# A change to a kernel

A Trainium2 kernel in Tile for eight cores. Each change is traced through the code before it is run; then its result is given, and at the end why.

## The reference

~~~python
import numpy as np
import jax
import jax.numpy as jnp
def _softmax(x, axis=-1):
    return jax.nn.softmax(x, axis=axis)
def _gelu(x):
    return jax.nn.gelu(x, approximate=True)
def _silu(x):
    return jax.nn.silu(x)
def _sigmoid(x):
    return jax.nn.sigmoid(x)
def _layernorm(x, axis=-1, eps=1e-05):
    m = jnp.mean(x, axis=axis, keepdims=True)
    v = jnp.var(x, axis=axis, keepdims=True)
    return (x - m) / jnp.sqrt(v + eps)
def _scatter_add(tgt, idx, src, axis=0):
    return tgt.at[idx].add(src)
def _segment_sum(src, seg, n):
    return jax.ops.segment_sum(src, seg, n)
kernel_name = 'mk_seq_preln_d1_jaxref_r8_d3fe8d'
def setup_float32(seed: int=0):
    np.random.seed(seed)
    _w = jnp.asarray
    def _L0_attn_setup():
        import jax, jax.numpy as jnp
        import numpy as np
        H = 8
        LN_EPS = 1e-05
        key = jax.random.key(0)
        ks = jax.random.split(key, 4)
        B, S, D = (4, 256, 128)
        x = jax.random.normal(ks[0], (B, S, D), dtype=jnp.float32)
        sc = 1.0 / np.sqrt(D)
        Wq = jax.random.normal(ks[1], (D, D), dtype=jnp.float32) * sc
        Wk = jax.random.normal(ks[2], (D, D), dtype=jnp.float32) * sc
        Wv = jax.random.normal(ks[3], (D, D * H), dtype=jnp.float32) * sc
        return {'x': x, 'Wq': Wq, 'bq': jnp.zeros((D,), jnp.float32), 'Wk': Wk, 'bk': jnp.zeros((D,), jnp.float32), 'Wv': Wv, 'bv': jnp.zeros((D * H,), jnp.float32), 'gamma': jnp.ones((D,), jnp.float32), 'beta': jnp.zeros((D,), jnp.float32)}
    _L0_attn_in = _L0_attn_setup()
    def _L0_ffn_setup():
        import jax, jax.numpy as jnp
        import numpy as np
        NUM_EXPERTS = 8
        TOP_K = 2
        D_MODEL = 128
        D_HID = 512
        BATCH, SEQ = (2, 256)
        key = jax.random.key(0)
        ks = jax.random.split(key, 5)
        s = 0.02
        return {'x': jax.random.normal(ks[0], (BATCH, SEQ, D_MODEL), dtype=jnp.float32), 'Wg': jax.random.normal(ks[1], (D_MODEL, NUM_EXPERTS), dtype=jnp.float32) * s, 'bg': jnp.zeros((NUM_EXPERTS,), dtype=jnp.float32), 'W0': jax.random.normal(ks[2], (NUM_EXPERTS, D_MODEL, D_HID), dtype=jnp.float32) * s, 'b0': jnp.zeros((NUM_EXPERTS, D_HID), dtype=jnp.float32), 'W1': jax.random.normal(ks[3], (NUM_EXPERTS, D_MODEL, D_HID), dtype=jnp.float32) * s, 'b1': jnp.zeros((NUM_EXPERTS, D_HID), dtype=jnp.float32), 'W2': jax.random.normal(ks[4], (NUM_EXPERTS, D_HID, D_MODEL), dtype=jnp.float32) * s, 'b2': jnp.zeros((NUM_EXPERTS, D_MODEL), dtype=jnp.float32)}
    _L0_ffn_in = _L0_ffn_setup()
    _d = {'L0_attn_x': _L0_attn_in['x'], 'L0_attn_Wq': _L0_attn_in['Wq'], 'L0_attn_bq': _L0_attn_in['bq'], 'L0_attn_Wk': _L0_attn_in['Wk'], 'L0_attn_bk': _L0_attn_in['bk'], 'L0_attn_Wv': _L0_attn_in['Wv'], 'L0_attn_bv': _L0_attn_in['bv'], 'L0_attn_gamma': _L0_attn_in['gamma'], 'L0_attn_beta': _L0_attn_in['beta'], 'L0_ffn_Wg': _L0_ffn_in['Wg'], 'L0_ffn_bg': _L0_ffn_in['bg'], 'L0_ffn_W0': _L0_ffn_in['W0'], 'L0_ffn_b0': _L0_ffn_in['b0'], 'L0_ffn_W1': _L0_ffn_in['W1'], 'L0_ffn_b1': _L0_ffn_in['b1'], 'L0_ffn_W2': _L0_ffn_in['W2'], 'L0_ffn_b2': _L0_ffn_in['b2']}
    _x0 = _d['L0_attn_x']
    _d['L0_attn_x'] = jax.random.normal(jax.random.fold_in(jax.random.key(0), 1), (2, 2048, 128), dtype=_x0.dtype)
    del _x0
    return _d
def reference_float32(L0_attn_x, L0_attn_Wq, L0_attn_bq, L0_attn_Wk, L0_attn_bk, L0_attn_Wv, L0_attn_bv, L0_attn_gamma, L0_attn_beta, L0_ffn_Wg, L0_ffn_bg, L0_ffn_W0, L0_ffn_b0, L0_ffn_W1, L0_ffn_b1, L0_ffn_W2, L0_ffn_b2):
    def _L0_attn_ref(x, Wq, bq, Wk, bk, Wv, bv, gamma, beta):
        import jax, jax.numpy as jnp
        import numpy as np
        H = 8
        LN_EPS = 1e-05
        B, S, D = x.shape
        dk = D // H
        mu = jnp.mean(x, axis=-1, keepdims=True)
        var = jnp.mean(jnp.square(x - mu), axis=-1, keepdims=True)
        xn = (x - mu) * jax.lax.rsqrt(var + LN_EPS) * gamma + beta
        q = (xn @ Wq + bq).reshape(B, S, H, dk).transpose(0, 2, 1, 3)
        k = (xn @ Wk + bk).reshape(B, S, H, dk).transpose(0, 2, 1, 3)
        v = (xn @ Wv + bv).reshape(B, S, H, D).transpose(0, 2, 1, 3)
        scores = jnp.einsum('bhsd,bhtd->bhst', q, k) / jnp.sqrt(jnp.asarray(dk, x.dtype))
        p = jax.nn.softmax(scores, axis=-1)
        att = jnp.einsum('bhst,bhtd->bhsd', p, v)
        out = att.reshape(S, B, D, H).sum(axis=-1).reshape(B, S, D)
        return out
    def _L0_ffn_ref(x, Wg, bg, W0, b0, W1, b1, W2, b2):
        import jax, jax.numpy as jnp
        import numpy as np
        NUM_EXPERTS = 8
        TOP_K = 2
        D_MODEL = 128
        D_HID = 512
        BATCH, SEQ = (2, 256)
        n, s, d = x.shape
        gate_logits = x @ Wg + bg
        top_vals, top_idx = jax.lax.top_k(gate_logits, TOP_K)
        w = jax.nn.softmax(top_vals, axis=-1)
        combine = jnp.sum(jax.nn.one_hot(top_idx, NUM_EXPERTS, dtype=x.dtype) * w[..., None], axis=-2)
        xf = x.reshape(n * s, d)
        h = jnp.einsum('td,edh->eth', xf, W0) + b0[:, None, :]
        g = jax.nn.silu(jnp.einsum('td,edh->eth', xf, W1) + b1[:, None, :])
        y = jnp.einsum('eth,ehd->etd', h * g, W2) + b2[:, None, :]
        out = jnp.einsum('te,etd->td', combine.reshape(n * s, NUM_EXPERTS), y)
        return out.reshape(n, s, d)
    x = L0_attn_x
    x = x + _L0_attn_ref(_layernorm(x, axis=-1), L0_attn_Wq, L0_attn_bq, L0_attn_Wk, L0_attn_bk, L0_attn_Wv, L0_attn_bv, L0_attn_gamma, L0_attn_beta)
    x = x + _L0_ffn_ref(_layernorm(x, axis=-1), L0_ffn_Wg, L0_ffn_bg, L0_ffn_W0, L0_ffn_b0, L0_ffn_W1, L0_ffn_b1, L0_ffn_W2, L0_ffn_b2)
    return x
_drawn_inputs = setup_float32
def setup_float32(seed=0):
    import zlib
    import numpy as np
    out = dict(_drawn_inputs(seed))
    spreads = {'L0_attn_bq': (0.0, 0.1),
     'L0_attn_bk': (0.0, 2.0),
     'L0_attn_bv': (0.0, 0.1),
     'L0_attn_gamma': (1.0, 0.2),
     'L0_attn_beta': (0.0, 0.1),
     'L0_ffn_bg': (0.0, 0.1),
     'L0_ffn_b0': (0.0, 0.8),
     'L0_ffn_b1': (0.0, 0.8),
     'L0_ffn_b2': (0.0, 0.493)}
    factors = {'L0_ffn_W0': 6.904, 'L0_ffn_W1': 6.964, 'L0_ffn_W2': 6.312}
    for name, (base, spread) in spreads.items():
        noise = np.random.default_rng([zlib.crc32(name.encode()), seed]).standard_normal(out[name].shape)
        drawn = base * np.exp(spread * noise) if base else spread * noise
        out[name] = jnp.asarray(drawn.astype(out[name].dtype))
    for name, factor in factors.items():
        out[name] = (out[name] * factor).astype(out[name].dtype)
    return out
def setup_inputs():
    return {k: jnp.asarray(v).astype(jnp.bfloat16) for k, v in setup_float32(0).items()}
def reference(**inputs):
    out = reference_float32(**{k: v.astype(jnp.float32) for k, v in inputs.items()})
    return jax.tree.map(lambda v: v.astype(jnp.bfloat16), out)
~~~

## The kernel

This version passes the check below.

~~~python
import numpy as np
import concourse.bass as bass
import concourse.tile as tile
from concourse import mybir
from concourse.masks import make_identity
F32 = mybir.dt.float32
BF16 = mybir.dt.bfloat16
F16 = mybir.dt.float16
U32 = mybir.dt.uint32
AF = mybir.ActivationFunctionType
OP = mybir.AluOpType
AX = mybir.AxisListType
EPS = 1e-5
SHIFT = 7.0
def input_shard_spec():
    hp = ("core_b", "hbm")
    return {
        "L0_attn_x": ("core_a", None, None),
        "L0_attn_Wq": (None, hp),
        "L0_attn_bq": (hp,),
        "L0_attn_Wk": (None, hp),
        "L0_attn_bk": (hp,),
        "L0_attn_Wv": (None, hp),
        "L0_attn_bv": (hp,),
    }
def kernel(tc, ins, outs):
    nc = tc.nc
    x = ins["L0_attn_x"]
    out = outs[0]
    pe, dve, act, pool, sp = nc.tensor, nc.vector, nc.scalar, nc.gpsimd, nc.sync
    import contextlib
    with contextlib.ExitStack() as st:
        cst = st.enter_context(tc.sbuf_pool(name="cst", bufs=1))
        wrk = st.enter_context(tc.sbuf_pool(name="wrk", bufs=2))
        slw = st.enter_context(tc.sbuf_pool(name="slw", bufs=1))
        ppool = st.enter_context(tc.sbuf_pool(name="pp", bufs=8))
        psS = st.enter_context(tc.psum_pool(name="psS", bufs=2))
        psP = st.enter_context(tc.psum_pool(name="psP", bufs=1))
        xt = cst.tile([128, 16, 128], BF16, name="xt")
        xsrc = x[0].rearrange("(p n) d -> p n d", n=16)
        wk = cst.tile([128, 32], BF16, name="wk")
        wq = cst.tile([128, 32], BF16, name="wq")
        wv = cst.tile([128, 256], BF16, name="wv")
        gba = cst.tile([128, 1], BF16, name="gba")
        gbb = cst.tile([128, 1], BF16, name="gbb")
        bqr = cst.tile([1, 32], BF16, name="bqr")
        bvr = cst.tile([8, 32], BF16, name="bvr")
        xr = cst.tile([128, 2, 2, 128], BF16, name="xr")
        sp.dma_start(out=xt[:, 0:4, :], in_=xsrc[:, 0:4, :])
        sp.dma_start(out=gba[:], in_=ins["L0_attn_gamma"][:].rearrange("(p o) -> p o", o=1))
        sp.dma_start(out=wk[:], in_=ins["L0_attn_Wk"][:, :])
        sp.dma_start(out=wq[:], in_=ins["L0_attn_Wq"][:, :])
        sp.dma_start(out=xt[:, 4:8, :], in_=xsrc[:, 4:8, :])
        sp.dma_start(out=gbb[:], in_=ins["L0_attn_beta"][:].rearrange("(p o) -> p o", o=1))
        sp.dma_start(out=bqr[:], in_=ins["L0_attn_bq"][:].rearrange("(o c) -> o c", o=1))
        sp.dma_start(out=wv[:], in_=ins["L0_attn_Wv"][:, :])
        sp.dma_start(out=xt[:, 8:12, :], in_=xsrc[:, 8:12, :])
        sp.dma_start(out=xt[:, 12:16, :], in_=xsrc[:, 12:16, :])
        sp.dma_start(out=bvr[:], in_=ins["L0_attn_bv"][:].rearrange("(c k) -> k c", k=8))
        pid = sp.partition_id()
        xrows = x[0][bass.ds((pid % 4) * 512, 512), :]
        w1s = cst.tile([128, 8, 512], BF16, name="w1s")
        w0s = cst.tile([128, 8, 512], BF16, name="w0s")
        w2s = cst.tile([128, 8, 4, 128], BF16, name="w2s")
        w1b = cst.tile([128, 8, 512], BF16, name="w1b")
        w0b = cst.tile([128, 8, 512], BF16, name="w0b")
        W0, W1, W2 = ins["L0_ffn_W0"], ins["L0_ffn_W1"], ins["L0_ffn_W2"]
        wg = cst.tile([128, 8], BF16, name="wg")
        wgb = cst.tile([128, 8], BF16, name="wgb")
        b2 = cst.tile([8, 128], BF16, name="b2")
        for k in range(2):
            es = slice(4 * k, 4 * k + 4)
            for ws, wb, W in ((w1s, w1b, W1), (w0s, w0b, W0)):
                sp.dma_start(out=ws[0:127, es], in_=W[es, 0:127, :].rearrange("e d h -> d e h"))
                sp.dma_start(out=wb[0:127, es], in_=W[es, 127:128, :].rearrange("e o h -> o e h").broadcast_to([127, 4, 512]))
            if k == 0:
                sp.dma_start(out=w1s[127:128, :, :], in_=ins["L0_ffn_b1"][:, :].unsqueeze(0))
                sp.dma_start(out=w0s[127:128, :, :], in_=ins["L0_ffn_b0"][:, :].unsqueeze(0))
                sp.dma_start(out=xr[:], in_=xrows.rearrange("(h p u) d -> p h u d", h=2, u=2))
                sp.dma_start(out=wg[0:127], in_=ins["L0_ffn_Wg"][0:127, :])
                dve.memset(wgb[:], 0.0)
                sp.dma_start(out=wgb[0:127], in_=ins["L0_ffn_Wg"][127:128, :].broadcast_to([127, 8]))
                sp.dma_start(out=wg[127:128], in_=ins["L0_ffn_bg"][:].unsqueeze(0))
                sp.dma_start(out=b2[:], in_=ins["L0_ffn_b2"][:, :])
        for k in range(2):
            es = slice(4 * k, 4 * k + 4)
            sp.dma_start(out=w2s[:, es], in_=W2[es, :, :].rearrange("e (j p) d -> p e j d", p=128))
        scr = cst.tile([128, 1], F32, name="scr")
        zz = cst.tile([128, 512], BF16, name="zz")
        idb = cst.tile([128, 128], BF16, name="idb")
        idf = cst.tile([128, 128], F32, name="idf")
        amat = cst.tile([128, 128], F32, name="amat")
        gw = cst.tile([128, 128], F32, name="gw")
        wvf = cst.tile([128, 32], F32, name="wvf")
        gv = cst.tile([128, 32], F32, name="gv")
        ones1 = cst.tile([8, 128], BF16, name="ones1")
        oneb = cst.tile([1, 1], BF16, name="oneb")
        mhalf = cst.tile([128, 8], F32, name="mhalf")
        ebase = cst.tile([128, 1], F32, name="ebase")
        mone = cst.tile([128, 1], F32, name="mone")
        vall = cst.tile([128, 16, 2, 17], F16, name="vall")
        sgn = cst.tile([128, 2], F32, name="sgn")
        iota = cst.tile([128, 8], F32, name="iota")
        res012 = cst.tile([128, 3, 128], BF16, name="res012")
        res3 = cst.tile([128, 128], BF16, name="res3")
        res = [res012[:, 0], res012[:, 1], res012[:, 2], res3[:]]
        okt = [cst.tile([128, 8], BF16, name=f"okt{k}") for k in range(2)]
        gd1 = cst.tile([128, 8], BF16, name="gd1")
        gd2 = cst.tile([128, 8], BF16, name="gd2")
        onec = cst.tile([128, 1], BF16, name="onec")
        idh = cst.tile([128, 128], F16, name="idh")
        kT = cst.tile([128, 2048], BF16, name="kT")
        qT = [cst.tile([128, 2048], BF16, name=f"qT{h}") for h in range(2)]
        xff = [cst.tile([128, 128], F32, name=f"xff{u}") for u in range(4)]
        ET = mybir.EngineType
        st.enter_context(tc.manual_schedule(engines={ET.PE, ET.Activation, ET.DVE, ET.Pool, ET.SP}))
        dve.memset(idb[:], 0.0)
        pool.affine_select(out=idb[:], in_=idb[:], compare_op=OP.not_equal, fill=1.0, base=0, pattern=[[-1, 128]], channel_multiplier=1)
        dve.memset(scr[:], 1.0)
        act.activation(scr[:], scr[:], AF.Exp)
        dve.memset(zz[:], 0.0)
        def warm(n, tag):
            wm = psP.tile([128, 512], F32, name="wm", tag=tag)
            for _ in range(n):
                pe.matmul(wm[:], zz[:, 0:128], zz[:], start=True, stop=True)
        warm(2, "y")
        warm(2, "h")
        dve.memset(gw[:, 32:96], 0.0)
        dve.tensor_copy(idf[:], idb[:])
        dve.tensor_scalar(amat[:], idf[:], 1.0 / 128.0, None, OP.subtract)
        KPAD = float(np.array([0x3F803F80], dtype=np.uint32).view(np.float32)[0])
        assert -4.0 * SHIFT / 32.0 == -0.875
        QPAD = float(np.array([0xBF60BF60], dtype=np.uint32).view(np.float32)[0])
        def pad(t, c0, c1, v):
            pool.memset(t[96:128, c0 * 512 : c1 * 512].bitcast(F32), v)
        pad(kT, 0, 1, KPAD)
        pad(qT[0], 0, 1, QPAD)
        pool.memset(oneb[:], 1.0)
        pool.memset(mhalf[:], -0.5)
        pool.memset(vall[:], 1.0)
        pool.memset(mone[:], -1.0)
        pool.memset(ones1[:], 1.0)
        pool.memset(ebase[:], 2.718281828459045)
        pad(qT[0], 1, 2, QPAD)
        pad(kT, 1, 4, KPAD)
        for e in range(8):
            pool.memset(iota[:, e : e + 1], float(e))
        for k in range(2):
            pool.memset(sgn[:, k : k + 1], k - 0.5)
        for u in range(4):
            pool.memset(xff[u][:, 127:128], 1.0)
        for u in range(2):
            pool.memset(okt[u][:], 1.0)
        pool.memset(onec[:], 1.0)
        pool.tensor_copy(idh[:], idb[:])
        gbf = cst.tile([128, 2], F32, name="gbf")
        wh = cst.tile([128, 3, 96], BF16, name="wh")
        wvh = cst.tile([128, 32], BF16, name="wvh")
        wvl = cst.tile([128, 32], BF16, name="wvl")
        wr3 = cst.tile([128, 2, 96], BF16, name="wr3")
        bq3 = cst.tile([1, 2, 96], BF16, name="bq3")
        wl = cst.tile([128, 3, 96], BF16, name="wl")
        qb = cst.tile([128, 2], F32, name="qb")
        bvb = cst.tile([128, 32], F32, name="bvb")
        xrb = cst.tile([128, 2, 2, 128], F32, name="xrb")
        xT = cst.tile([128, 2048], BF16, name="xT")
        Rb = cst.tile([96, 2048], F32, name="Rb")
        stt_ = cst.tile([128, 16, 6], F32, name="bnst")
        mv = cst.tile([128, 16, 2], F32, name="mv")
        vv = cst.tile([128, 16], F32, name="vv")
        rr = cst.tile([128, 16], F32, name="rr")
        wps = {}
        def prep_w1():
            dve.tensor_copy(gbf[:, 0:1], gba[:])
            dve.tensor_scalar(gw[:, 0:32], wk[:], gbf[:, 0:1], None, OP.mult)
            dve.tensor_scalar(gw[:, 32:128].rearrange("p (h c) -> p h c", c=48)[:, :, 0:16], wq[:].rearrange("p (h c) -> p h c", h=2), gbf[:, 0:1], None, OP.mult)
            wps["k"] = psP.tile([128, 128], F32, name="wps", tag="pv")
            pe.matmul(wps["k"][:, 0:96], amat[:], gw[:, 0:96], start=True, stop=True)
            rep = wps["k"][:, 0:96].rearrange("p (a c) -> p a c", a=3).unsqueeze(2).broadcast_to([128, 3, 3, 32])
            act.copy(wh[:].rearrange("p a (r c) -> p a r c", r=3), rep)
        def prep_w2():
            rep = wps["k"][:, 0:96].rearrange("p (a c) -> p a c", a=3).unsqueeze(2).broadcast_to([128, 3, 3, 32])
            dve.tensor_tensor(wl[:].rearrange("p a (r c) -> p a r c", r=3), rep, wh[:].rearrange("p a (r c) -> p a r c", r=3), OP.subtract)
        def prep_qb():
            pool.memset(wr3[:], 0.0)
            pool.memset(bq3[:], 0.0)
            for h in range(2):
                hs = slice(h * 16, h * 16 + 16)
                pool.tensor_copy(wr3[:, h].rearrange("p (r c) -> p r c", r=3)[:, :, hs], wq[:, hs].unsqueeze(1).broadcast_to([128, 3, 16]))
                pool.tensor_copy(bq3[:, h].rearrange("p (r c) -> p r c", r=3)[:, :, hs], bqr[:, hs].unsqueeze(1).broadcast_to([1, 3, 16]))
        def qb_mm():
            t = psP.tile([128, 2], F32, name="qbp", tag="pv")
            wps["q"] = t
            for h in range(2):
                pe.matmul(t[0:96, h : h + 1], wr3[:, h, :], gbb[:],
                          start=(h == 0), stop=False, skip_group_check=True)
                pe.matmul(t[0:96, h : h + 1], bq3[:, h, :], oneb[:],
                          start=False, stop=(h == 1), skip_group_check=True)
        def prep_qb2():
            dve.tensor_copy(qb[0:96, :], wps["q"][0:96, :])
        def prep_v():
            dve.tensor_copy(gbf[:, 1:2], gbb[:])
            dve.tensor_reduce(wvf[:], wv[:].rearrange("p (c k) -> p c k", k=8), AX.X, OP.add)
            dve.tensor_scalar(gv[:], wvf[:], gbf[:, 0:1], None, OP.mult)
            t = psP.tile([128, 32], F32, name="wvp", tag="pv")
            wps["v"] = t
            pe.matmul(t[:], amat[:], gv[:], start=True, stop=True)
        def prep_v2():
            t = wps["v"]
            dve.tensor_copy(wvh[:], t[:])
            dve.tensor_tensor(wvl[:], t[:], wvh[:], OP.subtract)
        def prep_bv2():
            t = psP.tile([128, 32], F32, name="bvp", tag="g")
            wps["b"] = t
            pe.matmul(t[:], gbf[:, 1:2].broadcast_to([128, 128]), wvf[:], start=True, stop=False)
            pe.matmul(t[:], ones1[:], bvr[:], start=False, stop=True)
        def prep_bv4():
            dve.tensor_copy(bvb[:], wps["b"][:])
        def prep_bv3():
            for h in range(2):
                pool.tensor_tensor(
                    xrb[:, h].rearrange("p u (a b) -> p (u a) b", b=16), xr[:, h].rearrange("p u (a b) -> p (u a) b", b=16),
                    bvb[:, h * 16 : h * 16 + 16].unsqueeze(1).broadcast_to([128, 16, 16]), OP.add)
        def stats(c, now=True):
            ns = range(4 * c, 4 * c + 4)
            cs = slice(4 * c, 4 * c + 4)
            for n in ns:
                dve.bn_stats(stt_[:, n, :], xt[:, n, :])
            for n in ns:
                dve.bn_aggr(mv[:, n, :], stt_[:, n, :])
            dve.tensor_scalar(vv[:, cs], mv[:, cs, 1], 1.0 + EPS, EPS * EPS, OP.mult, OP.add)
            if now:
                rpow(c)
        def stats_a(c):
            for n in range(4 * c, 4 * c + 4):
                dve.bn_stats(stt_[:, n, :], xt[:, n, :])
        def stats_b(c):
            cs = slice(4 * c, 4 * c + 4)
            for n in range(4 * c, 4 * c + 4):
                dve.bn_aggr(mv[:, n, :], stt_[:, n, :])
            dve.tensor_scalar(vv[:, cs], mv[:, cs, 1], 1.0 + EPS, EPS * EPS, OP.mult, OP.add)
        def rpow(c):
            cs = slice(4 * c, 4 * c + 4)
            pool.tensor_tensor(rr[:, cs], vv[:, cs], mhalf[:, 0:4], OP.pow)
        PT = {}
        def trans(c, eng, tag):
            th = psP.tile([128, 512], BF16, name="th", tag=tag)
            for k in range(4):
                pe.transpose(th[:, k * 128 : k * 128 + 128], xt[:, 4 * c + k, :], idb[:])
            eng(xT[:, c * 512 : c * 512 + 512], th[:])
        def rbc_mm(c, tag="h"):
            rp = psP.tile([128, 512], F32, name="rp", tag=tag)
            PT[("r", c)] = rp
            for k in range(4):
                n = 4 * c + k
                pe.transpose(rp[0:96, k * 128 : k * 128 + 128], rr[:, n : n + 1].broadcast_to([128, 96]), idf[:])
        def rbc_ev(c, eng):
            eng(Rb[:, c * 512 : c * 512 + 512], PT.pop(("r", c))[0:96, :])
        def rbc(c, eng):
            rbc_mm(c)
            rbc_ev(c, eng)
        def proj_mm(j, c, ps):
            sl = slice(c * 512, c * 512 + 512)
            pe.matmul(ps[0:96, :], wh[:, j, :], xT[:, sl], start=True, stop=False)
            pe.matmul(ps[0:96, :], wl[:, j, :], xT[:, sl], start=False, stop=True)
        def proj_tmp(c, ps):
            tmp = wrk.tile([96, 512], F32, name="ptmp", tag="ptmp", bufs=3)
            dve.tensor_tensor(tmp[:], ps[0:96, :], Rb[:, c * 512 : c * 512 + 512], OP.mult)
            return tmp
        def proj_hi(j, c, tmp, eng):
            sl = slice(c * 512, c * 512 + 512)
            if j == 0:
                (act.copy if eng is act else eng.tensor_copy)(kT[0:96, sl], tmp[:])
            elif eng is act:
                act.activation(qT[j - 1][0:96, sl], tmp[:], AF.Identity, bias=qb[0:96, j - 1 : j])
            else:
                eng.tensor_scalar(qT[j - 1][0:96, sl], tmp[:], qb[0:96, j - 1 : j], None, OP.add)
        def proj_lo(j, c, tmp, eng):
            sl = slice(c * 512, c * 512 + 512)
            if j == 0:
                eng.tensor_tensor(kT[64:96, sl], tmp[64:96, :], kT[64:96, sl], OP.subtract)
            else:
                dst = qT[j - 1][32:64, sl]
                eng.scalar_tensor_tensor(dst, tmp[32:64, :], qb[32:64, j - 1 : j], dst, OP.add, OP.subtract)
        def proj_a(j, c, tag):
            ps = psP.tile([128, 512], F32, name="pj", tag=tag)
            proj_mm(j, c, ps)
            PT[(j, c)] = proj_tmp(c, ps)
        def proj_a1(j, c, tag):
            ps = psP.tile([128, 512], F32, name="pj", tag=tag)
            PT[(j, c)] = ps
            pe.matmul(ps[0:96, :], wh[:, j, :], xT[:, c * 512 : c * 512 + 512], start=True, stop=False)
        def proj_a2(j, c):
            ps = PT[(j, c)]
            pe.matmul(ps[0:96, :], wl[:, j, :], xT[:, c * 512 : c * 512 + 512], start=False, stop=True)
            PT[(j, c)] = proj_tmp(c, ps)
        def proj_b(j, c, hi, lo):
            tmp = PT.pop((j, c))
            proj_hi(j, c, tmp, hi)
            proj_lo(j, c, tmp, lo)
        def proj_b1(j, c):
            proj_hi(j, c, PT[(j, c)], dve)
        def proj_b2(j, c):
            proj_lo(j, c, PT[(j, c)], dve)
        def proj_all(j, c, tag, hi, lo):
            ps = psP.tile([128, 512], F32, name="pj", tag=tag)
            proj_mm(j, c, ps)
            tmp = proj_tmp(c, ps)
            proj_hi(j, c, tmp, hi)
            proj_lo(j, c, tmp, lo)
        def vproj(c, tag):
            vp = psP.tile([128, 8, 32], F32, name="vp", tag=tag)
            PT[("v", c)] = vp
            for k in range(8):
                n = 8 * c + k
                tsl = slice(n * 128, n * 128 + 128)
                pe.matmul(vp[:, k, :], xT[:, tsl], wvh[:], start=(k == 0), stop=False, skip_group_check=True)
                pe.matmul(vp[:, k, :], xT[:, tsl], wvl[:], start=False, stop=(k == 7), skip_group_check=True)
        def vproj_b(c):
            cs = slice(8 * c, 8 * c + 8)
            vp = PT.pop(("v", c))
            dve.tensor_tensor(vall[:, cs, :, 0:16], vp[:].rearrange("p k (h c) -> p k h c", h=2),
                              rr[:, cs].unsqueeze(2).unsqueeze(3).broadcast_to([128, 8, 2, 16]), OP.mult)
        wgf = cst.tile([128, 8], F32, name="wgf")
        b2f = cst.tile([8, 128], BF16, name="b2f")
        def prep_expert(e):
            for ws, wb in ((w1s, w1b), (w0s, w0b)):
                pool.tensor_tensor(ws[0:127, e, :], ws[0:127, e, :], wb[0:127, e, :], OP.subtract)
        def prep_gate():
            pool.tensor_tensor(wgf[:], wg[:], wgb[:], OP.subtract)
            pool.tensor_scalar(b2f[:], b2[:], 2.0, None, OP.mult)
        P_ = {}
        S_ = {}
        PV = {}
        ST = {}
        def qk(un, st, keep=0):
            hl, u = un // 2, un % 2
            s = psS.tile([128, 1024], F32, name="S", tag="S")
            if keep:
                pe.matmul(s[:, 0:keep], kT[:, 0:128], qT[0][:, 0:keep], start=True, stop=True)
            for k, (i, c) in enumerate(st):
                o = u * 1024 + c * 512
                pe.matmul(s[:, k * 512 : k * 512 + 512], kT[:, i * 128 : i * 128 + 128], qT[hl][:, o : o + 512], start=True, stop=True)
            S_[(un, tuple(st))] = s
        def ex(un, st):
            s = S_.pop((un, tuple(st)))
            p = ppool.tile([128, 1024], F16, name="p", tag="p")
            act.activation(p[:], s[:], AF.Exp, scale=0.25)
            P_[(un, tuple(st))] = p
        def pvs(un, st, stop=False):
            hl = un // 2
            first = un not in PV
            if first:
                PV[un] = psP.tile([128, 8, 17], F32, name="pvt", tag="pv")
            pv = PV[un]
            p = P_.pop((un, tuple(st)))
            for k, (i, c) in enumerate(st):
                for m in range(4):
                    pe.matmul(pv[:, c * 4 + m, :], p[:, k * 512 + m * 128 : k * 512 + m * 128 + 128], vall[:, i, hl, :],
                              start=(first and k == 0 and m == 0), stop=stop, skip_group_check=True)
        def pre_a(un):
            hl, u = un // 2, un % 2
            pv = PV.pop(un)
            rec = wrk.tile([128, 8], F32, name="rec")
            dve.reciprocal(rec[:], pv[:, :, 16])
            x1 = wrk.tile([128, 128], F32, name="x1")
            x1v = x1[:].rearrange("p (a b) -> p a b", a=8)
            dve.tensor_tensor(x1v, pv[:, :, 0:16], rec[:].unsqueeze(2).broadcast_to([128, 8, 16]), OP.mult)
            ST[un] = dict(x1=x1, rec=rec, silu=un == 3)
        def check(un):
            rec = ST[un]["rec"]
            pool.tensor_scalar(gd1[:], rec[:], 1.6e-5, None, OP.is_gt)
            pool.tensor_scalar(gd2[:], rec[:], 16.0, None, OP.is_lt)
            pool.tensor_tensor(gd1[:], gd1[:], gd2[:], OP.mult)
            pool.tensor_tensor(okt[0][:], okt[0][:], gd1[:], OP.mult)
        FL = {}
        def verdict(k, tag):
            v = psP.tile([1, 8], F32, name="vd", tag=tag)
            pe.matmul(v[:], onec[:], okt[k][:], start=True, stop=True)
            f = cst.tile([1, 1], F32, name=f"vf{k}")
            dve.tensor_reduce(f[:], v[:], AX.X, OP.add)
            fi = cst.tile([1, 1], mybir.dt.int32, name=f"vi{k}")
            dve.tensor_scalar(fi[:], f[:], 1023.5, None, OP.is_lt)
            FL[k] = fi
        def flag(k):
            return nc.values_load_multi_w_load_instructions(FL[k][0:1, 0:1], min_val=0, max_val=1, bass_reorder=False)[1][0]
        def slow_att(un):
            hl, u = un // 2, un % 2
            pv = psP.tile([128, 8, 17], F32, name="pvt", tag="pv")
            PV[un] = pv
            for m in range(8):
                qs = qT[hl][:, u * 1024 + m * 128 : u * 1024 + m * 128 + 128]
                mx = wrk.tile([128, 4], F32, name="mx")
                def score(c):
                    sc = psP.tile([128, 512], F32, name="sc", tag="gh"[c % 2])
                    pe.matmul(sc[:], qs, kT[:, c * 512 : c * 512 + 512], start=True, stop=True)
                    return sc
                for c in range(4):
                    dve.tensor_reduce(mx[:, c : c + 1], score(c)[:], AX.X, OP.max)
                nm = wrk.tile([128, 1], F32, name="nm")
                dve.tensor_reduce(nm[:], mx[:], AX.X, OP.max)
                dve.tensor_scalar(nm[:], nm[:], -0.25, None, OP.mult)
                for c in range(4):
                    p = wrk.tile([128, 512], F16, name="p2")
                    act.activation(p[:], score(c)[:], AF.Exp, scale=0.25, bias=nm[:])
                    pt = psP.tile([128, 512], F16, name="pt", tag="y")
                    for j in range(4):
                        pe.transpose(pt[:, j * 128 : j * 128 + 128], p[:, j * 128 : j * 128 + 128], idh[:])
                    ps = wrk.tile([128, 512], F16, name="ps")
                    dve.tensor_copy(ps[:], pt[:])
                    for j in range(4):
                        i = c * 4 + j
                        pe.matmul(pv[:, m, :], ps[:, j * 128 : j * 128 + 128], vall[:, i, hl, :],
                                  start=(m == 0 and i == 0), stop=(m == 7 and i == 15), skip_group_check=True)
        slow_ = False
        def slow(un):
            nonlocal wrk, slow_
            slow_ = True
            fast, wrk = wrk, slw
            slow_att(un)
            pre_a(un)
            ST[un]["silu"] = True
            pre_a2(un)
            pre_a3(un)
            pre_b(un)
            pre_c(un)
            gate_a(un)
            gate_b(un)
            gate_c(un)
            gate_d(un)
            rs_ = slw.tile([128, 128], BF16, name="rs_")
            ST[un]["res"] = rs_
            for e in range(8):
                ffn_upg(un, e)
                ffn_uph(un, e)
                ffn_nl(un, e)
                ffn_nl2(un, e)
                ffn_down(un, e)
                ffn_acc(un, e)
            pool.tensor_copy(res[un], rs_[:])
            wrk = fast
        def pre_a2(un):
            hl, u = un // 2, un % 2
            x1 = ST[un]["x1"]
            (pool if un in (1, 2) else dve).tensor_tensor(x1[:], x1[:], xrb[:, hl, u, :], OP.add)
        def pre_a3(un):
            x1 = ST[un]["x1"]
            bs = wrk.tile([128, 6], F32, name="bs")
            m2 = wrk.tile([128, 2], F32, name="m2")
            dve.bn_stats(bs[:], x1[:])
            dve.bn_aggr(m2[:], bs[:])
            ve = wrk.tile([128, 1], F32, name="ve")
            (pool if un in (1, 2) else dve).tensor_scalar(ve[:], m2[:, 1:2], EPS, None, OP.add)
            rs = wrk.tile([128, 1], F32, name="rs")
            pool.tensor_tensor(rs[:], ve[:], mhalf[:, 0:1], OP.pow)
            ST[un].update(m2=m2, rs=rs)
        def pre_b(un):
            d = ST[un]
            xn = xff[un]
            (pool if un in (1, 2) else dve).tensor_scalar(xn[:, 0:127], d["x1"][:, 0:127], d["m2"][:, 0:1], d["rs"][:], OP.subtract, OP.mult)
        def pre_c(un, tag="y", between=None):
            d = ST[un]
            xn = xff[un]
            tp = psP.tile([128, 128], F32, name="tp", tag=tag)
            pe.transpose(tp[:], xn[:], idf[:])
            xTb = wrk.tile([128, 128], BF16, name="xTb")
            xTf = wrk.tile([128, 128], F32, name="xTf")
            dve.tensor_copy(xTb[:], tp[:])
            if between:
                between()
            dve.tensor_copy(xTf[:], tp[:])
            d["xTb"], d["xTf"] = xTb, xTf
        def gate_a(un, tag="y"):
            gate_a1(un, tag)
            gate_a2(un)
        def gate_a1(un, tag):
            d = ST[un]
            lg = psP.tile([128, 8], F32, name="lg", tag=tag)
            pe.matmul(lg[:], d["xTf"][:], wgf[:], start=True, stop=True)
            d["lg"] = lg
        def gate_a2(un):
            d = ST[un]
            lg = d["lg"]
            lgs = wrk.tile([128, 8], F32, name="lgs")
            dve.tensor_copy(lgs[:], lg[:])
            m8 = wrk.tile([128, 8], F32, name="m8")
            i8 = wrk.tile([128, 8], U32, name="i8")
            dve.max(m8[:], lgs[:])
            dve.max_index(i8[:], m8[:], lgs[:])
            d["m8"], d["i8"] = m8, i8
        def gate_b(un):
            d = ST[un]
            m8, i8 = d["m8"], d["i8"]
            df = wrk.tile([128, 1], F32, name="df")
            pool.tensor_tensor(df[:], m8[:, 1:2], m8[:, 0:1], OP.subtract)
            e_ = wrk.tile([128, 1], F32, name="ex")
            pool.tensor_tensor(e_[:], ebase[:], df[:], OP.pow)
            idx = wrk.tile([128, 2], F32, name="idx")
            pool.tensor_copy(idx[:], i8[:, 0:2])
            sm = wrk.tile([128, 1], F32, name="sm")
            pool.tensor_scalar(sm[:], e_[:], 1.0, 1.0 if d["silu"] else 2.0, OP.add, OP.mult)
            w1 = wrk.tile([128, 1], F32, name="w1")
            pool.tensor_tensor(w1[:], sm[:], mone[:], OP.pow)
            w2 = wrk.tile([128, 1], F32, name="w2")
            pool.tensor_tensor(w2[:], w1[:], e_[:], OP.mult)
            c1 = wrk.tile([128, 8], F32, name="c1")
            cc = wrk.tile([128, 8], F32, name="cc")
            pool.tensor_scalar(c1[:], iota[:], idx[:, 0:1], w1[:], OP.is_equal, OP.mult)
            pool.tensor_scalar(cc[:], iota[:], idx[:, 1:2], w2[:], OP.is_equal, OP.mult)
            pool.tensor_tensor(cc[:], cc[:], c1[:], OP.add)
            ccb = wrk.tile([128, 8], BF16, name="ccb")
            pool.tensor_copy(ccb[:], cc[:])
            d["cc"], d["ccb"] = cc, ccb
        def gate_b1(un):
            d = ST[un]
            m8 = d["m8"]
            df = wrk.tile([128, 1], F32, name="df")
            dve.tensor_tensor(df[:], m8[:, 1:2], m8[:, 0:1], OP.subtract)
            th = wrk.tile([128, 1], F32, name="thd")
            act.activation(th[:], df[:], AF.Tanh, scale=0.5)
            d["th"] = th
            idx = wrk.tile([128, 2], F32, name="idx")
            dve.tensor_copy(idx[:], d["i8"][:, 0:2])
            oh = wrk.tile([128, 2, 8], F32, name="oh")
            dve.tensor_tensor(oh[:], iota[:].unsqueeze(1).broadcast_to([128, 2, 8]), idx[:].unsqueeze(2).broadcast_to([128, 2, 8]), OP.is_equal)
            d["oh"] = oh
        def gate_b2(un):
            d = ST[un]
            w = wrk.tile([128, 2], F32, name="w12")
            oh = d["oh"]
            dve.tensor_scalar(w[:], sgn[:], d["th"][:], 0.5, OP.mult, OP.add)
            dve.tensor_tensor(oh[:], oh[:], w[:].unsqueeze(2).broadcast_to([128, 2, 8]), OP.mult)
            cc = wrk.tile([128, 8], F32, name="cc")
            dve.tensor_tensor(cc[:], oh[:, 0], oh[:, 1], OP.add)
            ccb = wrk.tile([128, 8], BF16, name="ccb")
            dve.tensor_tensor(ccb[:], oh[:, 0], oh[:, 1], OP.add)
            d["cc"], d["ccb"] = cc, ccb
        def gate_c(un, tag="y"):
            d = ST[un]
            ct = psP.tile([8, 128], BF16, name="ct", tag=tag)
            pe.transpose(ct[:], d["ccb"][:], idb[:])
            cts = wrk.tile([8, 128], BF16, name="cts")
            d["cts"], d["ct"] = cts, ct
            if un != 3 or slow_:
                gate_c2(un)
        def gate_c2(un):
            d = ST[un]
            dve.tensor_copy(d["cts"][:], d["ct"][:])
        def gate_d(un, tag="y"):
            d = ST[un]
            bp = psP.tile([128, 128], F32, name="bp", tag=tag)
            pe.matmul(bp[:], d["cts"][:], (b2 if d["silu"] else b2f)[:], start=True, stop=True)
            d["bp"] = bp
            if un != 3 or slow_:
                gate_d2(un)
        def gate_d2(un):
            d = ST[un]
            dve.tensor_tensor(d["x1"][:], d["x1"][:], d["bp"][:], OP.add)
        def ffn_upg(un, e, big=False):
            d = ST[un]
            if big:
                gh = psS.tile([128, 1024], F32, name="S", tag="S")
                g, h = gh[:, 0:512], gh[:, 512:1024]
            else:
                g = psP.tile([128, 512], F32, name="g", tag="g")[:]
                h = psP.tile([128, 512], F32, name="h", tag="h")[:]
            d[("gh", e)] = (g, h)
            for j in range(4):
                pe.matmul(g[:, j * 128 : j * 128 + 128], w1s[:, e, j * 128 : j * 128 + 128], d["xTb"][:], start=(j == 0), stop=(j == 3), skip_group_check=True)
        def ffn_uph(un, e):
            d = ST[un]
            h = d[("gh", e)][1]
            for j in range(4):
                pe.matmul(h[:, j * 128 : j * 128 + 128], w0s[:, e, j * 128 : j * 128 + 128], d["xTb"][:], start=(j == 0), stop=(j == 3), skip_group_check=True)
        def ffn_nl(un, e):
            d = ST[un]
            g, h = d.pop(("gh", e))
            if d["silu"] or (un == 2 and e >= 6):
                f = 1.0 if d["silu"] else 2.0
                sl = wrk.tile([128, 512], BF16, name="sl", bufs=4)
                act.activation(sl[:], g, AF.Silu)
                if e in (1, 2, 4, 5, 6) or f == 2.0:
                    hc = wrk.tile([128, 512], BF16, name="hc", bufs=4)
                    act.activation(hc[:], h, AF.Copy, scale=f)
                    h = hc[:]
                d[("s", e)] = (sl, h)
            else:
                t = wrk.tile([128, 512], F32, name="t")
                act.activation(t[:], g, AF.Tanh, scale=0.5)
                s = wrk.tile([128, 512], F32, name="s")
                dve.scalar_tensor_tensor(s[:], t[:], 1.0, g, OP.add, OP.mult)
                d[("s", e)] = (s, h)
        def ffn_nl2(un, e):
            d = ST[un]
            s, h = d.pop(("s", e))
            uu = wrk.tile([128, 512], BF16, name="uu", bufs=4)
            dve.tensor_tensor(uu[:], s[:], h, OP.mult)
            d[("u", e)] = uu
        def ffn_down(un, e, tag="y"):
            d = ST[un]
            uu = d.pop(("u", e))
            y = psP.tile([128, 128], F32, name="yt", tag=tag) if tag else psS.tile([128, 1024], F32, name="S", tag="S")[:, 0:128]
            for j in range(4):
                pe.matmul(y[:, :], uu[:, j * 128 : j * 128 + 128], w2s[:, e, j, :], start=(j == 0), stop=(j == 3))
            d[("y", e)] = y
        def ffn_acc(un, e):
            d = ST[un]
            y = d.pop(("y", e))
            acc = d["x1"]
            if e == 7:
                if "res" not in d:
                    d["res"] = res[un]
                acc = d["res"]
            dve.scalar_tensor_tensor(acc if e == 7 and acc is res[un] else acc[:], y[:, :], d["cc"][:, e : e + 1], d["x1"][:], OP.mult, OP.add)
        outr = out[:, :, :].rearrange("b s d -> (b s) d").rearrange("(r h p u) d -> h u p r d", r=8, h=2, u=2)
        outr2 = out[:, :, :].rearrange("b s d -> (b s) d").rearrange("(r h p u) d -> h p r (u d)", r=8, h=2, u=2)[0]
        def send(src, n):
            evt = cst.tile([128, 8, n * 128], BF16, name=f"ev{n}")
            with tc.collective(replica_groups=[list(range(8))], shared_outs=[evt[:]], sems=1) as cc:
                (recv,) = cc.sems
                cc.remote_dma_broadcast_einops(evt[:], src, remote_sem=recv, repeat="R p f -> S p R f")
                cc.wait_inc(recv, 16, acquire=[evt[:]])
            if n == 3:
                sp.dma_start(out=outr2, in_=evt[:, :, 0:256])
                sp.dma_start(out=outr[1, 0], in_=evt[:, :, 256:384])
            else:
                sp.dma_start(out=outr[1, 1], in_=evt[:])
        acp, dcp = act.copy, dve.tensor_copy
        A = [[(0, 0), (1, 0)], [(2, 0), (3, 0)], [(0, 1), (1, 1)], [(2, 1), (3, 1)]]
        F = [[(i, 0), (i, 1)] for i in range(16)]
        trans(0, acp, "g")
        stats(0)
        warm(3, "h")
        prep_w1()
        trans(1, acp, "y")
        prep_qb()
        rbc(0, acp)
        stats(1)
        prep_w2()
        k0 = psS.tile([128, 1024], F32, name="S", tag="S")
        q0 = psS.tile([128, 1024], F32, name="S", tag="S")
        proj_mm(0, 0, k0[:, 0:512])
        proj_mm(1, 0, q0[:, 0:512])
        qb_mm()
        rbc_mm(1)
        warm(4, "y")
        tk = proj_tmp(0, k0[:, 0:512])
        tq = proj_tmp(0, q0[:, 0:512])
        proj_hi(0, 0, tk, act)
        prep_qb2()
        stats_a(2)
        proj_hi(1, 0, tq, act)
        pad(qT[0], 2, 4, QPAD)
        proj_lo(0, 0, tk, pool)
        rbc_ev(1, acp)
        proj_lo(1, 0, tq, dve)
        stats_b(2)
        rpow(2)
        trans(2, acp, "g")
        trans(3, acp, "pv")
        p1 = psP.tile([128, 512], F32, name="pj", tag="y")
        proj_mm(1, 1, p1)
        qk(0, A[0])
        ex(0, A[0])
        p2 = psP.tile([128, 512], F32, name="pj", tag="h")
        proj_mm(0, 1, p2)
        qk(0, A[1])
        tq = proj_tmp(1, p1)
        pad(qT[1], 0, 4, QPAD)
        proj_hi(1, 1, tq, dve)
        tk = proj_tmp(1, p2)
        proj_lo(1, 1, tq, dve)
        rbc_mm(2, "g")
        p1 = psP.tile([128, 512], F32, name="pj", tag="y")
        proj_mm(0, 2, p1)
        rbc_ev(2, acp)
        ex(0, A[1])
        proj_hi(0, 1, tk, dve)
        proj_lo(0, 1, tk, pool)
        qk(0, A[2])
        ex(0, A[2])
        p2 = psP.tile([128, 512], F32, name="pj", tag="h")
        proj_mm(0, 3, p2)
        qk(0, A[3])
        ex(0, A[3])
        stats_a(3)
        stats_b(3)
        rpow(3)
        qk(0, F[4])
        prep_v()
        prep_bv2()
        tk = proj_tmp(2, p1)
        prep_v2()
        prep_bv4()
        proj_hi(0, 2, tk, dve)
        proj_lo(0, 2, tk, pool)
        PT[(0, 3)] = None
        seq = [(un, F[i]) for un in range(4) for i in range(16)]
        seq[0:4] = [(0, st) for st in A]
        ev = {}
        def k3_tmp():
            PT[(0, 3)] = proj_tmp(3, p2)
        def at(g, f, *a):
            ev.setdefault(g, []).append((f, a))
        at(4, rbc_mm, 3, "y")
        at(5, rbc_ev, 3, acp)
        at(5, vproj, 0, "pv")
        at(5, vproj_b, 0)
        at(5, k3_tmp)
        at(5, proj_b, 0, 3, dve, pool)
        at(8, vproj, 1, "h")
        at(8, vproj_b, 1)
        at(8, prep_gate)
        for j, c, g1, g2, g3, tag in ((1, 2, 6, 7, 8, "y"), (2, 0, 9, 10, 11, "g"), (1, 3, 11, 12, 13, "y"),
                                      (2, 1, 13, 14, 15, "h"), (2, 2, 15, 16, 25, "g"), (2, 3, 17, 19, 29, "h")):
            at(g1, proj_a1, j, c, tag)
            at(g2, proj_a2, j, c)
            if c < 2 or j < 2:
                at(g3, proj_b, j, c, dve, dve)
            else:
                at(g3, proj_b1, j, c)
                at(g3 + 2, proj_b2, j, c)
        at(12, prep_bv3)
        for e, g in enumerate((9, 11, 12, 17, 22, 24, 26, 28)):
            at(g, prep_expert, e)
        for un in range(3):
            o = 16 * (un + 1)
            at(o, pre_a, un)
            at(o, pre_a2, un)
            at(o, pre_a3, un)
            at(o, pre_b, un)
            at(o + 3, pre_c, un)
            at(o + 4, gate_a, un)
            at(o + 4, gate_b, un)
            at(o + 10, gate_c, un)
            at(o + 12, gate_d, un)
            for e in range(8):
                at(o + 4 + 2 * e, ffn_upg, un, e)
                at(o + 4 + 2 * e, ffn_uph, un, e)
                at(o + 4 + 2 * e, ffn_nl, un, e)
                at(o + 4 + 2 * e + (e == 7), ffn_nl2, un, e)
                g = o + 7 + 2 * e + (e == 6)
                at(g, ffn_down, un, e)
                at(g, ffn_acc, un, e)
            at(o + 2, check, un)
        order = (gate_c, gate_d, ffn_uph, pre_c, pre_a2, ffn_nl, pre_a3, pre_b, gate_a, gate_b, ffn_nl2, ffn_down, ffn_acc)
        order_b = (ffn_uph, ffn_acc, ffn_nl, gate_a, gate_b, ffn_nl2)
        for g in range(4, 64):
            evs = ev.get(g, [])
            def run(*fs):
                for f, a in evs:
                    if f in fs:
                        f(*a)
            if g == 63:
                evs = [(f, a) for f, a in evs if f is not ffn_acc]
            ex(*seq[g])
            last = g % 16 == 0
            if g % 16 == 4 and g > 16:
                qk(*seq[g + 1])
                run(ffn_upg)
                run(ffn_down)
                pvs(*seq[g - 1])
            else:
                run(ffn_upg)
                if g < 16 or g % 16 == 1:
                    qk(*seq[g + 1])
                for k in {4: (), 5: (), 6: (0, 1), 7: (2, 3), 8: (4, 5), 9: (6, 7), 10: (8, 9)}.get(g, (g - 1,)):
                    pvs(*seq[k], stop=last)
                run(pre_a)
                if 16 <= g < 63 and g % 16 != 1:
                    qk(*seq[g + 1])
            for f in (order_b if g % 16 == 4 and g > 16 else order):
                run(f)
            for f, a in evs:
                if f not in order and f not in (ffn_upg, pre_a):
                    f(*a)
        rest = [x for g in range(64, 80) for x in ev.get(g, [])]
        def rem(f, e):
            for f_, a in rest:
                if f_ is f and a[1] == e:
                    f(*a) if f is not ffn_upg else f(*a, True)
        def wsm(n):
            wm = psP.tile([128, 512], F32, name="wms", tag="pv")
            for _ in range(n):
                pe.matmul(wm[:], zz[:, 0:128], zz[:], start=True, stop=True)
        rem(ffn_upg, 6)
        rem(ffn_uph, 6)
        pvs(*seq[63], stop=True)
        pre_a(3)
        check(3)
        pre_a2(3)
        pre_a3(3)
        rem(ffn_upg, 7)
        rem(ffn_uph, 7)
        ffn_down(2, 5, "h")
        rem(ffn_nl, 6)
        wsm(4)
        rem(ffn_nl, 7)
        rem(ffn_nl2, 6)
        verdict(0, "pv")
        ffn_down(2, 6, None)
        pre_b(3)
        ffn_acc(2, 4)
        rem(ffn_nl2, 7)
        pre_c(3, "pv", lambda: ffn_acc(2, 5))
        fA = flag(0)
        ffn_down(2, 7, "y")
        ffn_acc(2, 6)
        ffn_acc(2, 7)
        yt = ("y", "g", "h")
        with tc.If(fA == 0, preferred_fallthrough_block=True) as cond:
            ffn_upg(3, 0)
            ffn_uph(3, 0)
            ffn_nl(3, 0)
            ffn_upg(3, 1, True)
            ffn_uph(3, 1)
            gate_a1(3, "pv")
            ffn_nl2(3, 0)
            ffn_nl(3, 1)
            gate_a2(3)
            gate_b1(3)
            ffn_upg(3, 2, True)
            ffn_uph(3, 2)
            ffn_nl(3, 2)
            gate_b2(3)
            for e in range(8):
                if e > 0:
                    ffn_nl2(3, e)
                if e + 3 < 8:
                    ffn_upg(3, e + 3, e % 3 != 0)
                    ffn_uph(3, e + 3)
                    ffn_nl(3, e + 3)
                if e == 3:
                    gate_c2(3)
                if e == 4:
                    gate_d2(3)
                if e == 7:
                    ffn_acc(3, 5)
                ffn_down(3, e, ("y", "pv", "y", "pv", "y", "pv", "y", "h")[e])
                if e > 0 and e != 6:
                    ffn_acc(3, e - 1)
                if e == 2:
                    gate_c(3, "pv")
                if e == 3:
                    gate_d(3, "y")
            ffn_acc(3, 7)
        with cond.Else():
            for un in range(4):
                slow(un)
        send(res012[:].rearrange("p u d -> p (u d)"), 3)
        send(res3[:], 1)
~~~

## The check

Each version is built for the chip and then run in the instruction-level simulator with its race detector on. The run must end, and the outputs must be finite and agree with the reference within bounds. A version can fail by a data race, a semaphore race, a deadlock, NaN or inf, wrong values, a read of memory that it has not written, or a refusal by the build. The simulator fills memory that was never written with NaN and refuses most reads of bytes that still belong to an earlier tile. Tile gives a tile its slot at its first write; tiles of one tag take their slots in the order in which the code first writes them, while other ready work may be reordered; a deadlock over slots is found when the kernel is built. The race detector takes semaphore waits and drains, with what follows from them, as order. Queue order serves between TensorE's matmuls and transposes, except in the row-tile case below; on another engine it does not order a compute instruction's write after an earlier compute instruction's read, whatever the distance. It also counts as data races, when nothing orders them, two engines on one PSUM bank and 32-partition quadrant, reads included; two matmuls from different row tiles of one tiling mode into one bank and quadrant; and two Pool instructions in which different Q7 cores both read or both write the same 16 partitions, the cores being counted from each operand's start partition. A wait on an engine's compute instruction covers its earlier compute instructions. Most reads of SBUF or PSUM bytes last written under another tensor's name are refused, padding included.

## Change 1, to the kernel above

~~~diff
--- before.py
+++ after.py
@@ -575,11 +575,11 @@
         def ffn_nl(un, e):
             d = ST[un]
             g, h = d.pop(("gh", e))
-            if d["silu"] or (un == 2 and e >= 6):
+            if d["silu"] or (un == 2 and e >= 5):
                 f = 1.0 if d["silu"] else 2.0
                 sl = wrk.tile([128, 512], BF16, name="sl", bufs=4)
                 act.activation(sl[:], g, AF.Silu)
-                if e in (1, 2, 4, 5, 6) or f == 2.0:
+                if e in (1, 2, 4, 5, 6, 7) and (un, e) != (2, 5) or f == 2.0 and e != 5:
                     hc = wrk.tile([128, 512], BF16, name="hc", bufs=4)
                     act.activation(hc[:], h, AF.Copy, scale=f)
                     h = hc[:]
@@ -737,8 +737,9 @@
             for e in range(8):
                 at(o + 4 + 2 * e, ffn_upg, un, e)
                 at(o + 4 + 2 * e, ffn_uph, un, e)
-                at(o + 4 + 2 * e, ffn_nl, un, e)
-                at(o + 4 + 2 * e + (e == 7), ffn_nl2, un, e)
+                late = 4 if un == 2 and e == 5 else 0
+                at(o + 4 + 2 * e + late, ffn_nl, un, e)
+                at(o + 4 + 2 * e + max(late, e == 7), ffn_nl2, un, e)
                 g = o + 7 + 2 * e + (e == 6)
                 at(g, ffn_down, un, e)
                 at(g, ffn_acc, un, e)
@@ -792,28 +793,29 @@
         pre_a3(3)
         rem(ffn_upg, 7)
         rem(ffn_uph, 7)
-        ffn_down(2, 5, "h")
+        rem(ffn_nl, 5)
+        rem(ffn_nl2, 5)
         rem(ffn_nl, 6)
         wsm(4)
+        verdict(0, "pv")
         rem(ffn_nl, 7)
+        ffn_down(2, 5, "h")
+        pre_b(3)
         rem(ffn_nl2, 6)
-        verdict(0, "pv")
+        pre_c(3, "pv", lambda: ffn_acc(2, 4))
+        fA = flag(0)
         ffn_down(2, 6, None)
-        pre_b(3)
-        ffn_acc(2, 4)
-        rem(ffn_nl2, 7)
-        pre_c(3, "pv", lambda: ffn_acc(2, 5))
-        fA = flag(0)
-        ffn_down(2, 7, "y")
+        ffn_acc(2, 5)
         ffn_acc(2, 6)
-        ffn_acc(2, 7)
-        yt = ("y", "g", "h")
         with tc.If(fA == 0, preferred_fallthrough_block=True) as cond:
             ffn_upg(3, 0)
             ffn_uph(3, 0)
             ffn_nl(3, 0)
+            rem(ffn_nl2, 7)
             ffn_upg(3, 1, True)
             ffn_uph(3, 1)
+            ffn_down(2, 7, "y")
+            ffn_acc(2, 7)
             gate_a1(3, "pv")
             ffn_nl2(3, 0)
             ffn_nl(3, 1)
@@ -824,6 +826,8 @@
             ffn_nl(3, 2)
             gate_b2(3)
             for e in range(8):
+                if e == 7:
+                    ffn_acc(3, 5)
                 if e > 0:
                     ffn_nl2(3, e)
                 if e + 3 < 8:
@@ -834,8 +838,6 @@
                     gate_c2(3)
                 if e == 4:
                     gate_d2(3)
-                if e == 7:
-                    ffn_acc(3, 5)
                 ffn_down(3, e, ("y", "pv", "y", "pv", "y", "pv", "y", "h")[e])
                 if e > 0 and e != 6:
                     ffn_acc(3, e - 1)
~~~

### Trace

1. The diff, hunk by hunk.
   - `ffn_nl`: unit 2 takes the Silu form from e >= 5 instead of 6, and the test that makes `hc` (SBUF, tag `hc`, 4 bufs) changes. Tags `g`, `h`, `sl` are touched.
   - Event table: for (2, 5), `ffn_nl` and `ffn_nl2` move 4 steps later.
   - Tail: `rem(ffn_nl, 5)` and `rem(ffn_nl2, 5)` are added. `verdict`, `pre_b`, `pre_c`, the downs and the accs of unit 2 are reordered. `yt` goes. PSUM tags `h`, `pv`, `y` and psS tag `S` are touched.
   - If block: `rem(ffn_nl2, 7)`, `ffn_down(2, 7, "y")` and `ffn_acc(2, 7)` move inside.
   - Loop over e: `ffn_acc(3, 5)` moves before `ffn_nl2(3, 7)`.

2. The new `hc` test, by Python precedence, is `(e in (...) and (un, e) != (2, 5)) or (f == 2.0 and e != 5)`.
   - (2, 5): f = 2.0; the first half is False, the second False. No `hc`; h stays in PSUM.
   - (2, 6) and (2, 7): both make `hc` = 2.0 * h.
   - (3, 0) and (3, 3): no `hc`. (3, 1), (3, 2), (3, 4) to (3, 7): `hc` = 1.0 * h.
   - `slow` sets `silu` True, so f = 1.0 there. Its (2, 5) has no `hc`, and needs no scale.

3. Does (2, 5) still get its factor of 2? The gate of unit 2 is `gate_b`, where `pool.tensor_scalar(sm[:], e_[:], 1.0, 1.0 if d["silu"] else 2.0, OP.add, OP.mult)` gives sm = 2(1 + e_). `pre_a` sets `silu=un == 3`, so unit 2 takes 2.0. Then w1 = 1/(2(1 + e_)), half the softmax weight, and w2 is half too.
   - The tanh form makes up for it: `s` = (tanh(g/2) + 1) * g = 2 * silu(g). (2, 6) and (2, 7) do so through `hc` = 2h. The bias does so through `b2f` = 2 * b2.
   - (2, 5) after the change: `sl` = silu(g), unscaled, and `d[("s", e)] = (sl, h)` with h unscaled. `ffn_nl2` computes `uu` = s * h with no factor. `ffn_down` uses the common `w2s`. `ffn_acc` multiplies by `d["cc"][:, 5:6]`, the halved weight. No line on this path doubles anything.
   - So for unit 2, expert 5 contributes half its matmul term, on the path the flag normally selects.

4. Size of that error. W0 and W1 have a spread near 0.02 * 6.9 = 0.14 over 128 normalised inputs, so g and h spread about 1.6 before biases. W2 spreads about 0.126 over 512 hidden values, giving y of the order of a few units. With top 2 of 8 experts, about a quarter of the 128 tokens of unit 2 on each core choose expert 5, with weights about 0.5. The missing part is near one unit against an output of a few units, far above bf16 rounding. `ffn_acc(2, 7)` carries it through `x1` into `res[2]`, which `send` delivers.

5. Does something stop the kernel earlier, such as a slot deadlock? For un = 2, o = 48: upg and uph of 5 at 62 (tags `g`, `h`), nl and nl2 of 5 at 66, hence in `rest`, and both are called by `rem`. `ffn_down(2, 4)` at 63 takes `y`; its acc is left out at 63 and comes inside `pre_c`.
   - `h`: `ffn_down(2, 5, "h")` comes after `rem(ffn_nl2, 5)`, the last reader of h(2, 5). Its `uu` is made by the same call.
   - `pv`: `pre_a(3)` reads the attention tile, then `wms`, then `vd` (read by `verdict`'s reduce), then `tp`, then `lg`; each reader is written before the next tile.
   - `S`: (2, 6) takes one slot, (2, 7) the other; both are read by `ffn_nl` on the Scalar engine, including the `hc` copy. `ffn_down(2, 6, None)` takes the slot of (2, 6), after that read. `ffn_upg(3, 1, True)` takes that of (2, 7), and `ffn_upg(3, 2, True)` that of y(2, 6), after `ffn_acc(2, 6)`.
   - `g`, `h` for (3, 0): after nl of (2, 5) and `ffn_acc(2, 5)`.
   - `y` for (2, 7): after `ffn_acc(2, 4)`, and freed by `ffn_acc(2, 7)` before `ffn_down(3, 0, "y")`.
   No cycle appears.

6. Does moving (2, 7) into the If leave `res[2]` unwritten? On the fast path `ffn_acc(2, 7)` writes it; on the other, `pool.tensor_copy(res[un], rs_[:])` does for un = 2. `ST[2]` is replaced by `pre_a` in `slow`. `sl` and `hc` of (2, 7) are written before the If and read in it, as `xTb` of unit 3 is. The order of additions stays 4, 5, 6, 7. This closes.

7. Loop hunk: `ffn_acc(3, 5)` at e == 7 precedes `ffn_nl2(3, 7)`; y(3, 5) in `pv` was written at e == 5, and acc 6 comes after the down of 7. `ffn_down(3, 7, "h")` follows h(3, 6), read into `hc`. No operand is illegal: `uu` of (2, 5) has one PSUM input (h) and one SBUF input (`sl`), within the Trainium skill's PSUM page rule of at most one PSUM tensor input for a VectorE instruction.

8. Bank conflicts: with the readers above, Tile orders each reuse. `ffn_nl2(2, 5)` reads `h` on the Vector engine while the Scalar engine reads `g`; these are separate tags, so separate banks.

9. Weighing: steps 5 to 8 show no earlier stop. Step 3 is certain on every schedule: expert 5 of unit 2 is added at half weight. The result is finite. The forecast is that the run ends and the comparison with the reference fails.

Verdict before the run: it gives wrong values (chance of passing: 4 in 100).

### Result

The version gave wrong values.

~~~text
AssertionError: relative error 9.745110e-02 > 2e-2
assert 0.09745110079870212 < 0.02
~~~

## Trying a fix

Step 3 found it: relative error 9.745110e-02 against 2e-2 is expert 5 of unit 2 at half weight. The repair must supply a factor of 2 without `hc`; `ffn_nl2` can do so in its multiply, only where `d["silu"]` is false, so `slow` stays unscaled.

~~~diff
--- before.py
+++ after.py
@@ -595,5 +595,8 @@
             s, h = d.pop(("s", e))
             uu = wrk.tile([128, 512], BF16, name="uu", bufs=4)
-            dve.tensor_tensor(uu[:], s[:], h, OP.mult)
+            if (un, e) == (2, 5) and not d["silu"]:
+                dve.scalar_tensor_tensor(uu[:], s[:], 2.0, h, OP.mult, OP.mult)
+            else:
+                dve.tensor_tensor(uu[:], s[:], h, OP.mult)
             d[("u", e)] = uu
         def ffn_down(un, e, tag="y"):
~~~

For (2, 5) `uu` becomes 2 * silu(g) * h, which cancels the half in `cc`. The operands, their engine and the order stay as they were: `s` in SBUF, `h` in PSUM, one Vector instruction, a form the tanh branch already uses. No tile is added. The remaining risk is a second fault hidden by the value error; the run reached its comparison, and steps 5 to 8 found none, so a pass is expected. Chance of passing: 94 in 100.

The patched version passed the check.

The run confirms that with the factor in `ffn_nl2` the outputs are within bounds; the patched version was not run on a chip. The patch cures the fault, adds no order and gives up no part of the change. Another place to mend is the `hc` test: dropping `and e != 5` would give (2, 5) its `act.activation(hc[:], h, AF.Copy, scale=f)`, at the price of the direct read of `h`.

## Why change 1 failed

The rule comes from the code: with the halved gate of `gate_b`, each expert's product must come out doubled. Before the change the test's `or f == 2.0` protected these lines: whenever unit 2 took the Silu form outside `slow`, the `hc` copy was made and carried the 2. The added `and e != 5` removed that cover for one pair. It is plain arithmetic, so a chip would compute the same wrong sum.

The trace in hindsight. Step 3 decided it and holds: it followed the halved weight in `cc` to a path with no doubling. Step 8 has one false clause: `ffn_nl2(2, 5)` cannot read `h` while the Scalar engine reads `g` of that pair, because it needs `sl`, which the Scalar engine makes from `g`, so the two reads come one after the other; that the two tags lie in separate banks holds. Step 4's sizes are estimates of spread; the message confirms only that the total error is above the bound, and gives no share per unit or expert. The patched version keeps the reordered tail, the down and accumulation of (2, 7) moved into the If, and the new `hc` test, and it passes, so in the simulator the doubts of steps 5 to 8 are settled for the arm that ran. On each core the test on `fA` selects one arm, and the other is not run there; which arm ran is not printed, but `slow` sets `silu` and redoes unit 2 with whole weights, so this fault can show only through the first arm.

To carry over. When one expert is switched between two forms of an activation, list every constant factor on its path, gate weight included, and check that the product is the same for that (unit, expert) pair under the new condition.
